# A change to a kernel

A Trainium2 kernel in raw Bass. Each change is traced through the code before it is run; then its result is given, and at the end why.

## The inputs

From the reference program:

~~~python
kernel_name = 'mk_recurrent_d1_jaxref_r8_937da6'
~~~

The reference program's inputs, by name, type and shape:

~~~text
L0_attn_x: float32 [8, 1024, 128]
L0_attn_x_proj_w: float32 [64, 128]
L0_attn_dt_proj_w: float32 [128, 32]
L0_attn_dt_proj_b: float32 [128]
L0_attn_A_log: float32 [128, 16]
L0_attn_D: float32 [128]
L0_attn_x_proj_b_w: float32 [64, 128]
L0_attn_dt_proj_b_w: float32 [128, 32]
L0_attn_dt_proj_b_b: float32 [128]
L0_attn_A_b_log: float32 [128, 16]
L0_attn_D_b: float32 [128]
L0_ffn_k0: bool [256, 512]
L0_ffn_k1: bool [512, 512]
L0_ffn_k2: bool [512, 128]
L0_ffn_s0: float32 []
L0_ffn_s1: float32 []
L0_ffn_s2: float32 []
~~~

## The kernel

This version passes the check below. Parts that the changes do not touch are left out, as marked.

~~~python
from contextlib import ExitStack
import concourse.bass as bass
from concourse import mybir
F32 = mybir.dt.float32
F32R = mybir.dt.float32r
U8 = mybir.dt.uint8
ALU = mybir.AluOpType
ACT = mybir.ActivationFunctionType
AX = mybir.AxisListType
P = 128
BANK = 512
EPS = 1e-5
EXP_AND_LN = "natural_log_exp_and_others"
LOG_SLACK = 7e-8
def after(eng, sem, count):
    if isinstance(count, int) and count <= 0:
        return
    eng.wait_ge(sem, count)
def build_scan_and_gate(nc, x, x_proj, dt_proj, dt_bias, A_log, D_skip, k0, k1, k2, scales, out):
    NB, L, D = x.shape
    S = A_log[0].shape[1]
    R = dt_proj[0].shape[1]
    F = k0.shape[1]
    SL = 4
    CH = P // SL
    SETS = S // SL
    BLOCKS = D // CH
    GROUPS = SETS * BLOCKS
    PAIR = 2 * SETS
    UNITS = 2 * GROUPS
    HALVES = L // BANK
    TILES = L // P
    TH = TILES // HALVES
    FM = F // P
    QUADS = 4
    NH = 8
    NCG = 8
    SHARE = 4
    BX_AHEAD = 3
    BELOW = 1 - 2.0 ** -11
    LEAD = 9
    assert D == P and F == BANK and HALVES == 2 and GROUPS == 16
    assert NB > 2 and UNITS % NCG == 0 and UNITS % NH == 0 and QUADS == SHARE == BLOCKS == SETS
    def place(s):
        k = s % GROUPS
        return s // GROUPS, k % PAIR // 2, 2 * (k // PAIR) + k % 2
    def last_use(g):
        return PAIR * (g // 2) + PAIR - 2 + g % 2
    def on_gpsimd(s):
        return s % SHARE == SHARE - 1
    def by_vector(b, s):
        return (UNITS - UNITS // SHARE) * b + s - s // SHARE
    def by_gpsimd(b, s):
        return UNITS // SHARE * b + s // SHARE
    ORDER = ((0, 1, 2, 3), (1, 0, 2, 3))
    U = UNITS
    body = [
        (0, (9, 9, 9, 9), "net1", 2, 0), (0, (10, 10, 10, 10), "net1", 3, 0), (0, (11, 11, 12, 12), "net2", 0, 0),
        (0, (13, 14), "net0", 1, 1), (0, (14, 15), "net0", 0, 1), (0, (15, 16), "net0", 2, 1), (0, (16, 17), "net0", 3, 1),
        (1, (17,), "turn", 0, 0), (1, (17,), "turn", 0, 1), (1, (18,), "delta", 0, 0), (1, (19,), "delta", 0, 1),
        (0, (20, 20, 20, 20), "net1", 0, 1), (0, (21, 21, 21, 21), "net1", 1, 1), (1, (21, 22), "BC", 0, 0),
        (1, (22, 23), "BC", 0, 1), (1, (23,), "log", 0, 0), (1, (23,), "log", 0, 1),
        (0, (24, 24, 24, 24), "net1", 2, 1), (0, (25, 25, 25, 25), "net1", 3, 1), (0, (26, 26, 27, 27), "net2", 0, 1),
        (1, (28, 29), "net0", 0, 0), (1, (29, 30), "net0", 1, 0), (1, (30, 31), "net0", 2, 0), (1, (31, U), "net0", 3, 0),
        (1, (U + 1,), "delta", 1, 0), (1, (U + 2,), "delta", 1, 1), (1, (U + 3, U + 3, U + 3, U + 4), "net1", 0, 0),
        (0, (U + 5,), "store", 0, 0), (0, (U + 5,), "store", 0, 1), (1, (U + 5, U + 6), "BC", 1, 0),
        (1, (U + 6, U + 7), "BC", 1, 1), (1, (U + 7,), "log", 1, 0), (1, (U + 7,), "log", 1, 1),
        (1, (U + 8, U + 8, U + 8, U + 8), "net1", 1, 0)]
    AT = dict(
        statistics=9, u_1=10, aggregate=10, rough_rstd=11, inverse=11, normalise=(13, 16),
        exp_0=20, small_0=21, constants=21, store_bc_0=24, log1p_0=23, softplus_0=24, u_0=27, silu=28,
        gate_y=U + 3, exp_1=U + 4, small_1=U + 5, skip_term=U + 6, softplus_1=U + 8, store_bc_1=U + 8)
    start = [(1, {"net0": tuple(min(u, UNITS - 2) for u in units), "BC": (25, 25) if units[0] < U else units}
              .get(step, units), step, arg, half) for ahead, units, step, arg, half in body if ahead == 1]
    start.sort(key=lambda part: part[1][0])
    end = [step for step in body if step[0] == 0]
    SETUP = 3
    FIRST_CONSTANTS = 27
    with ExitStack() as ctx:
        def sb(name, shape, dt=F32):
            return ctx.enter_context(nc.sbuf_tensor(name, shape, dt))
        def sem(name):
            return ctx.enter_context(nc.semaphore(name))
        ident = sb("ident", [P, P])
        select = sb("select", [P, SETS, P], F32R)
        gather = sb("gather", [P, CH])
        minus_ident = sb("minus_ident", [P, P], F32R)
        skip_diag = sb("skip_diag", [P, P])
        w0 = sb("w0", [P, F])
        w1 = sb("w1", [P, FM, F], F32R)
        w2 = sb("w2", [P, FM, D])
        w_delta = sb("w_delta", [D, 2, D])
        w_bc = sb("w_bc", [D, 2, P])
        neg_A = sb("neg_A", [P, 2, GROUPS])
        a_in = sb("a_in", [P, 2, GROUPS])
        bias_dt = sb("bias_dt", [D, 2])
        skips = sb("skips", [D, 3])
# ... lines 98 to 120 left out
        small = sb("small", [D, L])
        delta = sb("delta", [D, L])
        pos = sb("pos", [D, L])
        u = sb("u", [D, L])
        bc = sb("bc", [P, L])
        bc_rows = nc.dram_tensor("bc_rows", [2, 2 * S, L], F32).ap()
        bc_parts = sb("bc_parts", [P, L], F32R)
        d_rep = sb("d_rep", [P, BLOCKS, L])
        u_rep = sb("u_rep", [P, BLOCKS, L])
        B_sb = sb("B_sb", [P, SETS // 2, L])
        C_rep = sb("C_rep", [P, SETS, L])
        h = sb("h", [P, NH, L])
        ch = sb("ch", [P, NCG, L])
        first = h[:, NH - 1, :]
        xp_sb = first[0:R + 2 * S, 0:2 * D].rearrange("w (d c) -> w d c", d=2)
# ... lines 136 to 140 left out
        a_sc = third[0:BLOCKS, 0:2 * CH * S].rearrange("g (d t p) -> g d t p", d=2, t=SETS)
        k_in = ch[:, NCG - 1, :].bitcast(U8)
        k1_in = k_in[:, 0:FM * F].rearrange("p (t n) -> p t n", n=F)
        k0_in = k_in[:, FM * F:(FM + 2) * F].rearrange("p (t n) -> p t n", n=F)
        k2_in = k_in[:, (FM + 2) * F:(FM + 2) * F + FM * D].rearrange("p (t n) -> p t n", n=D)
        decay = ctx.enter_context(nc.psum_tensor("decay", [P, HALVES, BANK], F32))
        B_rep = ctx.enter_context(nc.psum_tensor("B_rep", [P, L], F32))
        y = ctx.enter_context(nc.psum_tensor("y", [P, L], F32))
        work = [ctx.enter_context(nc.psum_tensor(f"work{n}", [P, BANK], F32)) for n in range(2)]
# ... lines 150 to 179 left out
        delta_ready = sem("delta_ready")
        u_ready = sem("u_ready")
        bc_stored = sem("bc_stored")
        d_rep_loaded = [sem(f"d_rep_loaded{n}") for n in range(BLOCKS)]
        u_rep_loaded = [sem(f"u_rep_loaded{n}") for n in range(BLOCKS)]
# ... lines 185 to 200 left out
        ch_ready = sem("ch_ready")
        summed = sem("summed")
        gated_ready = sem("gated_ready")
        out_ready = sem("out_ready")
        def cols(half):
            return slice(half * BANK, (half + 1) * BANK)
        def steps(s, k):
            half = k if s < GROUPS else HALVES - 1 - k
            return half, slice(half * BANK, (half + 1) * BANK)
        def taken(i, ahead, units, step, arg, half):
            b = i + ahead
            if step == "net0":
                return h1_lo_ready, FM * (HALVES * b + half) + ORDER[half].index(arg) + 1
            if step == "net1":
                return h2_ready, FM * (HALVES * b + half) + arg + 1
            if step in ("delta", "BC", "log"):
                return {"delta": z_taken, "BC": bc_ready, "log": log1p_ready}[step], \
                    HALVES * (2 * b + arg) + half + 1
            return {"turn": xnT_ready, "net2": net_out, "store": out_ready}[step], HALVES * b + half + 1
        class Section:
            def __init__(self, steps, first, per_batch=0):
                self.steps, self.first, self.per_batch = steps, first, per_batch
            def parts(self, unit, i):
                for p, (ahead, units, step, arg, half) in enumerate(self.steps):
                    for t, u in enumerate(units):
                        if u == unit:
                            yield i + ahead, step, arg, half, (self.first + p) % 2, p, t
            def results(self, unit, i):
                for p, (ahead, units, step, arg, half) in enumerate(self.steps):
                    if units[-1] == unit:
                        n = self.first + p
                        yield p, i + ahead, step, arg, half, n % 2, n // 2 + i * (self.per_batch // 2)
            def halfway(self, unit, i):
                for p, (ahead, units, step, arg, half) in enumerate(self.steps):
                    if step in ("net0", "BC") and units[0] == unit:
                        yield p, i + ahead, step, arg, half, (self.first + p) % 2
        assert len(body) % 2 == 0
        opening = Section(start, SETUP)
        looped = Section(body, SETUP + len(start), len(body))
        closing = Section(end, SETUP + len(start) + (NB - 1) * len(body))
        def bank_free(eng, sec, i, p):
            if p >= 2:
                after(eng, *taken(i, *sec.steps[p - 2]))
            elif sec is opening:
                after(eng, setup_taken[(SETUP + p) % 2], 1 + p)
            else:
                after(eng, *taken(i - 1, *body[p - 2]))
        block = ctx.enter_context(nc.Block())
        @block.sync
        def _(sp):
            def load_x(b):
                after(sp, xnT_ready, HALVES * b)
                sp.dma_start(x_in[:], x[b].rearrange("(j p) d -> p j d", p=P)).then_inc(x_loaded, 16)
            def load_residual(b):
                after(sp, moved, 16 * (1 + HALVES) * b)
                sp.dma_start(x_res[:], x[b].rearrange("(j p) d -> p j d", p=P)).then_inc(moved, 16)
            def store_bc(b, d):
                after(sp, bc_ready, HALVES * (2 * b + d + 1))
                sp.dma_start(bc_rows[d], bc[2 * S * d:2 * S * (d + 1), :]).then_inc(bc_stored, 16)
            def spread_block(rep, source, g, loaded):
                for r in range(SL):
                    sp.dma_start(rep[r:P:SL, g, :], source[g * CH:(g + 1) * CH, :]).then_inc(loaded[g], 16)
            def spread_set(rep, slot, d, row, loaded):
                sp.dma_start(rep[:, slot, :], bc_rows[d, row:row + SL, :].unsqueeze(0).to_broadcast([CH, SL, L]))\
                    .then_inc(loaded[slot], 16)
            def load_first_blocks(b, d):
                after(sp, delta_ready, 2 * b + d + 1)
                for g in range(2):
                    spread_block(d_rep, delta, g, d_rep_loaded)
            def load_first_u(b, d):
                after(sp, u_ready, 2 * b + d + 1)
                for g in range(2):
                    spread_block(u_rep, u, g, u_rep_loaded)
            def load_second_block(phase, d, g):
                after(sp, a_ready[HALVES - 1], GROUPS * (phase - 1) + last_use(g) + 1)
                spread_block(d_rep, delta, g, d_rep_loaded)
            def load_second_u(b, d, g):
                pb, s = (b, last_use(g)) if d else (b - 1, GROUPS + last_use(g))
                if on_gpsimd(s):
                    after(sp, bx_gpsimd_ready, by_gpsimd(pb, s) + 1)
                else:
                    after(sp, bx_ready, by_vector(pb, s) + 1)
                spread_block(u_rep, u, g, u_rep_loaded)
            def load_sets(phase, d, t):
                after(sp, ch_ready, GROUPS * (phase - 1) + GROUPS - PAIR + 2 * t + 2)
                spread_set(C_rep, t, d, S + t * SL, C_rep_loaded)
                if t % 2 == 0:
                    spread_set(B_sb, t // 2, d, (t + 1) * SL, B_sb_loaded)
            def store(b):
                for half in range(HALVES):
                    after(sp, out_ready, HALVES * b + half + 1)
                    sp.dma_start(out[b, half * BANK:(half + 1) * BANK, :].rearrange("(j p) d -> p j d", p=P),
                                 x_res[:, half * TH:(half + 1) * TH, :]).then_inc(moved, 16)
            load_x(0)
            for d in range(2):
                sp.dma_start(xp_sb[:, d, :], x_proj[d]).then_inc(proj_loaded, 16)
                sp.dma_start(dt_sb[:, d, :], dt_proj[d]).then_inc(proj_loaded, 16)
                sp.dma_start(a_nat[:, d, :], A_log[d].rearrange("(g c) s -> g (c s)", c=CH)).then_inc(proj_loaded, 16)
            for d in range(2):
                sp.dma_start(bias_dt[:, d:d + 1], dt_bias[d].rearrange("(p a) -> p a", a=1)).then_inc(small_loaded, 16)
                sp.dma_start(skips[:, d:d + 1], D_skip[d].rearrange("(p a) -> p a", a=1)).then_inc(small_loaded, 16)
            for n in range(3):
                sp.dma_start(s_in[:, n:n + 1], scales[n].partition_broadcast(P)).then_inc(small_loaded, 16)
            sp.dma_start(k0_in, k0.rearrange("(t p) n -> p t n", p=P)).then_inc(nets_loaded, 16)
            sp.dma_start(k1_in, k1.rearrange("(t p) n -> p t n", p=P)).then_inc(nets_loaded, 16)
            sp.dma_start(k2_in, k2.rearrange("(t p) n -> p t n", p=P)).then_inc(nets_loaded, 16)
            def units(i, now=True, following=True, more=True):
                for s in range(LEAD, UNITS + LEAD):
                    for d in range(2):
                        b = i + 1 - d
                        if not (now if d else following):
                            continue
                        k = s - GROUPS * (1 - d)
                        opening = not now
                        if opening:
                            continue
                        if k == 10:
                            load_first_blocks(b, d)
                        if s == (AT["u_1"] + 1 if d else AT["u_0"] + 1):
                            load_first_u(b, d)
                        for t in range(SETS):
                            if k == 11 + 2 * t:
                                load_sets(2 * b + d, d, t)
                    if opening:
                        if s == AT["u_0"] + 1:
                            load_first_blocks(0, 0)
                            load_first_u(0, 0)
                            store_bc(0, 0)
                            sp.wait_ge(bc_stored, 16)
                            for t in range(SETS):
                                spread_set(C_rep, t, 0, S + t * SL, C_rep_loaded)
                                if t % 2 == 0:
                                    spread_set(B_sb, t // 2, 0, (t + 1) * SL, B_sb_loaded)
                            for g in range(2, BLOCKS):
                                spread_block(d_rep, delta, g, d_rep_loaded)
                                spread_block(u_rep, u, g, u_rep_loaded)
                    elif s - GROUPS in (0, 1) or following and s - UNITS in (0, 1):
                        g = 2 + s % 2
                        d = 1 if s < UNITS else 0
                        b = i if d else i + 1
                        if now or d == 0:
                            load_second_block(2 * b + d, d, g)
                            load_second_u(b, d, g)
                    if s == AT["u_1"] + 3 and now:
                        load_residual(i)
                    if s == AT["normalise"][1] + 4 and following and more:
                        load_x(i + 2)
                    if s == AT["store_bc_0"] and following and now:
                        store_bc(i + 1, 0)
                    if s == AT["store_bc_1"] and following:
                        store_bc(i + 1, 1)
                    if s == UNITS + 7 and now:
                        store(i)
            units(-1, now=False)
            with sp.Fori(0, NB - 2) as i:
                units(i)
            units(NB - 2, more=False)
            units(NB - 1, following=False)
            sp.wait_ge(moved, 16 * (1 + HALVES) * NB)
        @block.gpsimd
        def _(pool):
# ... lines 362 to 366 left out
            pool.memset(flat, 0.0).then_inc(select_built, 1)
            for n in range(QUADS):
                pool.wait_ge(select_built, n + 1)
                pool.affine_select(out=flat.rearrange("k (t c s) -> k t c s", t=SETS, s=SL),
# ... lines 371 to 374 left out
            def inverse(b):
                after(pool, rough_ready, b + 1)
                pool.tensor_tensor(square[:], rough[:], rough[:], ALU.mult).then_inc(newton_step, 1)
                after(pool, newton_step, 5 * b + 1)
                pool.tensor_tensor(square[:], square[:], half_var[:], ALU.mult).then_inc(newton_step, 1)
                after(pool, newton_step, 5 * b + 2)
                pool.tensor_tensor(square[:], square[:], one_and_half[:], ALU.add).then_inc(newton_step, 1)
                after(pool, newton_step, 5 * b + 3)
                pool.tensor_tensor(rstd[:], square[:], rough[:], ALU.mult).then_inc(newton_step, 1)
                after(pool, newton_step, 5 * b + 4)
                pool.tensor_tensor(shift[:], neg_mean[:], rstd[:], ALU.mult).then_inc(newton_step, 1)
            def small_log1p(phase):
                after(pool, slope_ready, phase + 1)
                pool.tensor_tensor(small[:], small[:], ez[:], ALU.mult).then_inc(small_ready, 1)
            def softplus(b, d):
                after(pool, log1p_ready, HALVES * (2 * b + d + 1))
                after(pool, u_ready, 2 * b + d)
                for g in range(BLOCKS):
                    after(pool, d_rep_loaded[g], 16 * SL * (2 * b + d))
                pool.tensor_tensor(delta[:], small[:], pos[:], ALU.add).then_inc(delta_ready, 1)
            def input_term(b, s):
                d, t, g = place(s)
                if s % PAIR == SHARE - 1:
                    after(pool, u_rep_loaded[g], 16 * SL * (2 * b + d + 1))
                if s % GROUPS < PAIR:
                    after(pool, B_sb_loaded[t // 2], 16 * (2 * b + d + 1))
                after(pool, ch_ready, UNITS * b + s - NH + 1)
                pool.tensor_tensor(h[:, s % NH, :], u_rep[:, g, :], B_sb[:, t // 2, :], ALU.mult)\
                    .then_inc(bx_gpsimd_ready, 1)
            def times_C(b, s, followed):
                n = UNITS * b + s
                d, t, g = place(s)
                after(pool, scanned[HALVES - 1], n + 1)
                after(pool, summed, UNITS // QUADS * b + (s - NCG) // QUADS + 1)
                if s % GROUPS < PAIR and s % 2 == 0:
                    after(pool, C_rep_loaded[t], 16 * (2 * b + d + 1))
                if s % GROUPS == GROUPS - PAIR + 1 and followed:
                    after(pool, bc_stored, 16 * (2 * b + d + 2))
                pool.tensor_tensor(ch[:, s % NCG, :], h[:, s % NH, :], C_rep[:, t, :], ALU.mult)\
                    .then_inc(ch_ready, 1)
            def units(i, first, last, now=True, following=True):
                for s in range(first, last):
                    if (now and s <= UNITS) or (following and s > UNITS):
                        times_C(*((i, s - 1) if s <= UNITS else (i + 1, s - 1 - UNITS)), s <= GROUPS or following)
                    if s == AT["inverse"] and following:
                        inverse(i + 1)
                    m = s + BX_AHEAD
                    if on_gpsimd(m) and ((now and m < UNITS) or (following and m >= UNITS)):
                        input_term(*((i, m) if m < UNITS else (i + 1, m - UNITS)))
                    if s == AT["small_0"] and following and now:
                        small_log1p(2 * (i + 1))
                    if s == AT["softplus_0"] and following and now:
                        softplus(i + 1, 0)
                    if s == AT["small_1"] and following:
                        small_log1p(2 * (i + 1) + 1)
                    if s == AT["softplus_1"] and following:
                        softplus(i + 1, 1)
            units(-1, LEAD, UNITS + LEAD, now=False)
            with pool.Fori(0, NB - 1) as i:
                units(i, LEAD, UNITS + LEAD)
            units(NB - 1, LEAD, UNITS + 1, following=False)
        @block.scalar
        def _(act):
            act.preload_act_table_set(EXP_AND_LN)
            def finish_constants():
                act.wait_ge(sign_step, 5)
                act.wait_ge(setup_taken[1], 1)
                act.activation(neg_A[:], a_in[:], ACT.Exp).then_inc(act_step, 1)
                act.wait_ge(act_step, 1)
                act.mul(neg_A[:], neg_A[:], -1.0).then_inc(act_step, 1)
                act.mul(s_net[:, 2:3], s_in[:, 2:3], 1.0).then_inc(act_step, 1)
                act.wait_ge(act_step, 3)
                act.wait_ge(select_built, 1 + QUADS)
                act.copy(select[:].rearrange("k t p -> k (t p)"), ch[:, 0, 0:SETS * P]).then_inc(const_ready, 1)
                act.wait_ge(const_ready, 1)
            def decay_half(b, s, k):
                n = UNITS * b + s
                d, t, g = place(s)
                at = t * BLOCKS + g
                if t == 0:
                    after(act, d_rep_loaded[g], 16 * SL * (2 * b + d + 1))
                after(act, scanned[k], n)
                act.activation(decay[:, k, :], d_rep[:, g, steps(s, k)[1]], ACT.Exp, scale=neg_A[:, d, at:at + 1])\
                    .then_inc(a_ready[k], 1)
            def evacuate(b, step, arg, half, bank, use):
                after(act, work_full[bank], use + 1)
                src = work[bank]
                if step == "turn":
                    after(act, u_ready, 2 * b)
                    act.copy(xnT[:, cols(half)], src[:]).then_inc(xnT_ready, 1)
                elif step == "delta":
                    phase = 2 * b + arg
                    after(act, delta_ready, phase)
                    after(act, small_ready, phase)
                    act.activation(ez[:, cols(half)], src[:], ACT.Abs, bias=bias_dt[:, arg:arg + 1])
                    act.activation(pos[:, cols(half)], src[:], ACT.Relu, bias=bias_dt[:, arg:arg + 1])\
                        .then_inc(z_taken, 1)
                elif step == "BC":
                    rows = slice(4 * S * arg + 2 * S, 4 * S * (arg + 1))
                    act.copy(bc_parts[rows, cols(half)], src[rows, :]).then_inc(bc_ready, 1)
                elif step == "net0":
                    act.activation(h1_lo[:, arg, :], src[:], ACT.Relu, scale=sign[:, 0:1]).then_inc(h1_lo_ready, 1)
                elif step == "net1":
                    act.activation(h2[:, arg, :], src[:], ACT.Relu, scale=s_net[:, 1:2]).then_inc(h2_ready, 1)
                elif step == "net2":
                    act.copy(gate[:, cols(half)], src[:]).then_inc(net_out, 1)
                elif step == "store":
                    act.copy(x_res[:, half * TH:(half + 1) * TH, :], src[:].rearrange("p (j d) -> p j d", d=D))\
                        .then_inc(out_ready, 1)
            def high_bc(b, arg, half, bank):
                after(act, bc_full, HALVES * (2 * b + arg) + half + 1)
                after(act, B_rep_ready, UNITS // 2 * b + GROUPS // 2 * (arg - 1))
                rows = slice(4 * S * arg, 4 * S * arg + 2 * S)
                act.copy(bc_parts[rows, cols(half)], work[bank][rows, :])
                after(act, bc_stored, 16 * (2 * b + arg - 1))
                rows = slice(2 * S * arg, 2 * S * (arg + 1))
                act.copy(bc[rows, cols(half)], work[bank][rows, :])\
                    .then_inc(bc_high_ready, 1)
            def high_h1(b, arg, half, bank):
                after(act, net0_full, FM * (HALVES * b + half) + ORDER[half].index(arg) + 1)
                act.activation(h1_hi[:, arg, :], work[bank][:], ACT.Relu, scale=s_net[:, 0:1])\
                    .then_inc(h1_hi_ready, 1)
            def high_part(b, step, arg, half, bank):
                {"net0": high_h1, "BC": high_bc}[step](b, arg, half, bank)
            def silu(b):
                after(act, net_out, HALVES * (b + 1))
                act.activation(gate[:], gate[:], ACT.Silu, scale=s_net[:, 2:3]).then_inc(gate_ready, 1)
                act.preload_act_table_set(EXP_AND_LN)
            def rough_rstd(b):
                after(act, moments_ready, b + 1)
                act.activation(rough[:], moments[:, :, 1], ACT.Ln, bias=eps[:, 0:1]).then_inc(log_var_ready, 1)
                after(act, log_var_ready, b + 1)
                act.activation(half_var[:], moments[:, :, 1], ACT.Identity, scale=-0.5, bias=half_eps[:, 0:1])
                act.activation(neg_mean[:], moments[:, :, 0], ACT.Identity, scale=-1.0)
                act.activation(rough[:], rough[:], ACT.Exp, scale=-0.5).then_inc(rough_ready, 1)
            def normalise(b, half):
                after(act, newton_step, 5 * (b + 1))
                for j in range(half * TH, (half + 1) * TH):
                    last = act.activation(x_in[:, j, :], x_in[:, j, :], ACT.Identity, scale=rstd[:, j:j + 1],
                                          bias=shift[:, j:j + 1])
                last.then_inc(xn_ready, 1)
            def exp_of(phase):
                after(act, z_taken, HALVES * (phase + 1))
                act.activation(ez[:], ez[:], ACT.Exp, scale=-1.0).then_inc(e_ready, 1)
                after(act, e_ready, phase + 1)
                after(act, delta_ready, phase)
                act.activation(small[:], ez[:], ACT.Identity, scale=-0.5, bias=1.0).then_inc(slope_ready, 1)
            def log_half(phase, half, bank):
                after(act, e_ready, phase + 1)
                act.activation(work[bank][:], ez[:, cols(half)], ACT.Ln, bias=1.0).then_inc(work_full[bank], 1)
            def units(i, sec, first, last, now=True, following=True):
                for s in range(first, last):
                    if (now and s <= UNITS) or (following and s > UNITS):
                        decay_half(*((i, s - 1) if s <= UNITS else (i + 1, s - 1 - UNITS)), 1)
                    if (now and s < UNITS) or (following and s >= UNITS):
                        decay_half(*((i, s) if s < UNITS else (i + 1, s - UNITS)), 0)
                    first_parts = {p: part for p, *part in sec.halfway(s, i)}
                    for p, b, step, arg, half, bank, use in sec.results(s, i):
                        if p in first_parts:
                            high_part(*first_parts.pop(p))
                        if step == "log":
                            bank_free(act, sec, i, p)
                            log_half(2 * b + arg, half, bank)
                        else:
                            evacuate(b, step, arg, half, bank, use)
                    for part in first_parts.values():
                        high_part(*part)
                    if s == AT["silu"] and now:
                        silu(i)
                    if s == AT["rough_rstd"] and following:
                        rough_rstd(i + 1)
                        if not now:
                            act.wait_ge(small_loaded, 16 * 7)
                    for half in range(HALVES):
                        if s == AT["normalise"][half] and following and now:
                            normalise(i + 1, half)
                    if s == AT["exp_0"] and following:
                        exp_of(2 * (i + 1))
                    if s == AT["constants"] and not now:
                        finish_constants()
                    if s == AT["exp_1"] and following:
                        exp_of(2 * (i + 1) + 1)
# ... lines 557 to 561 left out
        def _(dve):
# ... lines 563 to 571 left out
            def statistics(b):
                after(dve, x_loaded, 16 * (b + 1))
                for j in range(TILES):
                    last = dve.bn_stats(stats[:, j, :], x_in[:, j, :])
                last.then_inc(stats_ready, 1)
            def aggregate():
                for j in range(TILES):
                    last = dve.bn_aggr(moments[:, j, :], stats[:, j, :])
                last.then_inc(moments_ready, 1)
            def prepare_projections():
                dve.wait_ge(work_full[0], 1)
                for d in range(2):
                    src = work[0][:, d * (R + 2 * S) + R:(d + 1) * (R + 2 * S)]
                    last = dve.tensor_copy(w_bc[:, d, :].rearrange("p (n r) -> p n r", r=2 * S),
                                           src.unsqueeze(1).to_broadcast([D, QUADS, 2 * S]))
                last.then_inc(setup_taken[0], 1)
                dve.wait_ge(work_full[1], 1)
                dve.tensor_copy(a_in[:].rearrange("p d g -> p (d g)"), work[1][:, 2 * D:2 * D + 2 * GROUPS])
                dve.tensor_copy(dtT.rearrange("r d m -> r (d m)"), work[1][0:R, 0:2 * D])\
                    .then_inc(setup_taken[1], 1)
            def normalise_first():
                dve.wait_ge(newton_step, 5)
                for j in range(TILES):
                    last = dve.tensor_scalar(x_in[:, j, :], x_in[:, j, :], rstd[:, j:j + 1], shift[:, j:j + 1],
                                             ALU.mult, ALU.add)
                last.then_inc(xn_ready, HALVES)
            def finish_weights():
# ... lines 599 to 628 left out
                dve.tensor_scalar(minus_ident[:].rearrange("p (n r) -> p n r", r=2 * S),
                                  ones.unsqueeze(1).to_broadcast([P, QUADS, 2 * S]), -1.0, None, ALU.mult)\
                    .then_inc(minus_ready, 1)
            def first_softplus():
                dve.wait_ge(slope_ready, 1)
                dve.tensor_tensor(small[:], small[:], ez[:], ALU.mult).then_inc(small_ready, 1)
            def last_of_first_softplus():
                dve.wait_ge(log1p_ready, HALVES)
                dve.tensor_tensor(delta[:], small[:], pos[:], ALU.add).then_inc(delta_ready, 1)
            def log1p(phase, half, bank, use):
                after(dve, small_ready, phase + 1)
                after(dve, work_full[bank], use + 1)
                dve.scalar_tensor_tensor(out=small[:, cols(half)], in0=work[bank][:], scalar=-LOG_SLACK,
                                         in1=small[:, cols(half)], op0=ALU.add, op1=ALU.max).then_inc(log1p_ready, 1)
            def delta_times_x(b, d):
                after(dve, delta_ready, 2 * b + d + 1)
                after(dve, xnT_ready, HALVES * (b + 1))
                for g in range(BLOCKS):
                    after(dve, u_rep_loaded[g], 16 * SL * (2 * b + d))
                dve.tensor_tensor(u[:], delta[:], xnT[:], ALU.mult).then_inc(u_ready, 1)
            def input_term(b, s):
                d, t, g = place(s)
                if t == 0:
                    after(dve, u_rep_loaded[g], 16 * SL * (2 * b + d + 1))
                if s % 2 == 0:
                    after(dve, B_rep_ready, UNITS // 2 * b + s // 2 + 1)
                after(dve, ch_ready, UNITS * b + s - NH + 1)
                dve.tensor_tensor(h[:, s % NH, :], u_rep[:, g, :], B_rep[:], ALU.mult).then_inc(bx_ready, 1)
            def scan(b, s, k):
                n = UNITS * b + s
                half, t = steps(s, k)
                into = h[:, s % NH, t]
                a = decay[:, k, :]
                if s >= GROUPS:
                    into, a = h[:, s % NH, (half + 1) * BANK - 1:(half * BANK or None) and half * BANK - 1:-1], \
                        decay[:, k, ::-1]
                after(dve, a_ready[k], n + 1)
                if k == 0:
                    if on_gpsimd(s):
                        after(dve, bx_gpsimd_ready, by_gpsimd(b, s) + 1)
                    else:
                        after(dve, bx_ready, by_vector(b, s) + 1)
                    initial = 0.0
                else:
                    after(dve, scanned[0], n + 1)
                    edge = BANK - 1 if s < GROUPS else BANK
                    initial = h[:, s % NH, edge:edge + 1]
                dve.tensor_tensor_scan(into, a, into, initial, ALU.mult, ALU.add).then_inc(scanned[k], 1)
            def gate_y(b):
                after(dve, summed, UNITS // QUADS * (b + 1))
                after(dve, gate_ready, b + 1)
                dve.tensor_tensor(gate[:], y[:], gate[:], ALU.mult).then_inc(gated_ready, 1)
            def units(i, sec, first, last, now=True, following=True):
                for s in range(first, last):
                    if s == AT["aggregate"] and following:
                        after(dve, stats_ready, i + 2)
                        after(dve, xn_ready, HALVES * (i + 1))
                    if not on_gpsimd(s) and ((now and s < UNITS) or (following and s >= UNITS)):
                        input_term(*((i, s) if s < UNITS else (i + 1, s - UNITS)))
                    if (now and s <= UNITS) or (following and s > UNITS):
                        scan(*((i, s - 1) if s <= UNITS else (i + 1, s - 1 - UNITS)), 1)
                    if (now and s < UNITS) or (following and s >= UNITS):
                        scan(*((i, s) if s < UNITS else (i + 1, s - UNITS)), 0)
                    if s == AT["statistics"] and following:
                        statistics(i + 1)
                    if s == AT["aggregate"] and following:
                        aggregate()
                        if not now:
                            prepare_projections()
                    if s == AT["inverse"] and not now:
                        normalise_first()
                        finish_weights()
                    if s == AT["log1p_0"] and not now:
                        first_softplus()
                    for p, b, step, arg, half, bank, use in sec.results(s, i):
                        if step == "log":
                            log1p(2 * b + arg, half, bank, use)
                    if s == AT["log1p_0"] and not now:
                        last_of_first_softplus()
                    if s == AT["u_0"] and following:
                        delta_times_x(i + 1, 0)
                    if s == AT["u_1"] and now:
                        delta_times_x(i, 1)
                    if s == AT["gate_y"] and now:
                        gate_y(i)
            units(-1, opening, LEAD, UNITS + LEAD, now=False)
            with dve.Fori(0, NB - 1) as i:
                units(i, looped, LEAD, UNITS + LEAD)
            units(NB - 1, closing, LEAD, UNITS + LEAD, following=False)
        @block.tensor
        def _(pe):
# ... lines 720 to 722 left out
            W = R + 2 * S
# ... lines 724 to 728 left out
            for d in range(2):
                for t in range(SETS):
                    at = 2 * D + d * GROUPS + t * BLOCKS
                    last = pe.transpose(work[1][:, at:at + BLOCKS], a_sc[:, d, t, :], ident[0:BLOCKS, 0:BLOCKS])
            last.then_inc(work_full[1], 1)
            pe.wait_ge(setup_taken[0], 1)
            pe.wait_ge(setup_taken[1], 1)
            for d in range(2):
                last = pe.matmul(work[0][:, d * D:(d + 1) * D], xp_sb[0:R, d, :], dtT[:, d, :],
                                 start=True, stop=True)
            last.then_inc(work_full[0], 1)
            def replicate_B(b, s):
                d, t, g = place(s)
                rows = slice(4 * S * d, 4 * S * (d + 1))
                if s % GROUPS == 0:
                    after(pe, bc_ready, HALVES * (2 * b + d + 1))
                after(pe, bx_ready, by_vector(b, s))
                for half in range(HALVES):
                    last = pe.matmul(B_rep[:, cols(half)], select[rows, t, :], bc_parts[rows, cols(half)],
                                     start=True, stop=True)
                last.then_inc(B_rep_ready, 1)
            def sum_states(b, s):
                n = UNITS * b + s
                after(pe, ch_ready, n + 1)
                for half in range(HALVES):
                    for m in range(s - QUADS + 1, s + 1):
                        g = place(m)[2]
                        last = pe.matmul(y[g * CH:(g + 1) * CH, cols(half)], gather[:], ch[:, m % NCG, cols(half)],
                                         start=False, stop=(s == UNITS - 1), skip_group_check=True)
                last.then_inc(summed, 1)
            def skip_term(b):
                after(pe, gated_ready, b)
                for half in range(HALVES):
                    pe.matmul(y[:, cols(half)], skip_diag[:], xnT[:, cols(half)], start=True, stop=False,
                              skip_group_check=True)
            def background(b, step, arg, half, bank, t):
                dst = work[bank]
                if step == "turn":
                    after(pe, xn_ready, HALVES * b + half + 1)
                    for j in range(TH):
                        last = pe.transpose(dst[:, j * P:(j + 1) * P], x_in[:, half * TH + j, :], ident[:])
                elif step == "delta":
                    if arg == 0 and half == 0:
                        after(pe, xnT_ready, HALVES * (b + 1))
                    last = pe.matmul(dst[:], w_delta[:, arg, :], xnT[:, cols(half)], start=True, stop=True)
                elif step == "BC":
                    n = HALVES * (2 * b + arg) + half + 1
                    if t == 0:
                        pe.matmul(dst[:], w_bc[:, arg, :], xnT[:, cols(half)], start=True, stop=True)\
                            .then_inc(bc_full, 1)
                        return
                    rows = slice(4 * S * arg, 4 * S * arg + 2 * S)
                    after(pe, bc_high_ready, n)
                    last = pe.matmul(dst[:], minus_ident[rows, :], bc_parts[rows, cols(half)], start=False,
                                     stop=True, skip_group_check=True)
                elif step == "net0":
                    n = FM * (HALVES * b + half) + ORDER[half].index(arg) + 1
                    if t == 0:
                        pe.matmul(dst[:], w0[:, arg * P:(arg + 1) * P], xnT[:, cols(half)], start=True, stop=True)\
                            .then_inc(net0_full, 1)
                        return
                    after(pe, h1_hi_ready, n)
                    last = pe.matmul(dst[:], minus_sign[:], h1_hi[:, arg, :], start=False, stop=True,
                                     skip_group_check=True)
                elif step == "net1":
                    if t == 0 and arg == 0:
                        after(pe, h1_lo_ready, FM * (HALVES * b + half + 1))
                    for part in (h1_hi, h1_lo):
                        last = pe.matmul(dst[:], w1[:, t, arg * P:(arg + 1) * P], part[:, t, :],
                                         start=(t == 0 and part is h1_hi), stop=(t == FM - 1 and part is h1_lo))
                    if t < FM - 1:
                        return
                elif step == "net2":
                    if t == 0:
                        after(pe, h2_ready, FM * (HALVES * b + half + 1))
                    last = pe.matmul(dst[:], w2[:, t, :], h2[:, t, :], start=(t == 0), stop=(t == FM - 1))
                    if t < FM - 1:
                        return
                elif step == "store":
                    after(pe, moved, 16 * (1 + HALVES) * b + 16)
                    pe.matmul(dst[:], ident[:], x_res[:, half * TH:(half + 1) * TH, :].rearrange("p j d -> p (j d)"),
                              start=True, stop=False, skip_group_check=True)
                    after(pe, gated_ready, b + 1)
                    for j in range(TH):
                        at = (half * TH + j) * P
                        last = pe.matmul(dst[:, j * P:(j + 1) * P], gate[:, at:at + P], ident[:], start=False, stop=True,
                                         skip_group_check=True)
                last.then_inc(work_full[bank], 1)
            def units(i, sec, first, last, now=True, following=True):
                for s in range(first, last):
                    if s % 2 == 0 and ((now and s < UNITS) or (following and s >= UNITS)):
                        replicate_B(*((i, s) if s < UNITS else (i + 1, s - UNITS)))
                    if s % QUADS == 3 and (now and s - 4 < UNITS or following and s - 4 >= UNITS):
                        sum_states(*((i, s - 4) if s - 4 < UNITS else (i + 1, s - 4 - UNITS)))
                    if s == AT["skip_term"] and following:
                        skip_term(i + 1)
                    if s == AT["softplus_0"] and not now:
                        pe.wait_ge(minus_ready, 1)
                    if s == FIRST_CONSTANTS and not now:
                        pe.wait_ge(dve_step, 6)
                        pe.wait_ge(sign_step, 6)
                        pe.wait_ge(const_ready, 1)
                        pe.wait_ge(gather_ready, 1)
                    for b, step, arg, half, bank, p, t in sec.parts(s, i):
                        if step == "log":
                            continue
                        if t == 0:
                            bank_free(pe, sec, i, p)
                        background(b, step, arg, half, bank, t)
            units(-1, opening, LEAD, UNITS + LEAD, now=False)
            with pe.Fori(0, NB - 1) as i:
                units(i, looped, LEAD, UNITS + LEAD)
            units(NB - 1, closing, LEAD, UNITS + LEAD, following=False)
_PAIRS = ("x_proj", "dt_proj", "dt_bias", "A_log", "D_skip")
def kernel(**inputs):
    import numpy as np
    import concourse.bacc as bacc
    from concourse.bass_utils import run_bass_kernel_spmd
    a = {k: np.ascontiguousarray(v) for k, v in inputs.items()}
    arrays = {
        "x": a["L0_attn_x"],
        "x_proj0": a["L0_attn_x_proj_w"], "x_proj1": a["L0_attn_x_proj_b_w"],
        "dt_proj0": a["L0_attn_dt_proj_w"], "dt_proj1": a["L0_attn_dt_proj_b_w"],
        "dt_bias0": a["L0_attn_dt_proj_b"], "dt_bias1": a["L0_attn_dt_proj_b_b"],
        "A_log0": a["L0_attn_A_log"], "A_log1": a["L0_attn_A_b_log"],
        "D_skip0": a["L0_attn_D"], "D_skip1": a["L0_attn_D_b"],
        "k0": a["L0_ffn_k0"], "k1": a["L0_ffn_k1"],
        "k2": a["L0_ffn_k2"],
# ... lines 857 to 860 left out
    ap = {n: nc.dram_tensor(f"in_{n}", v.shape, mybir.dt.from_np(v.dtype), kind="ExternalInput").ap()
          for n, v in arrays.items()}
    out = nc.dram_tensor("out", a["L0_attn_x"].shape, F32, kind="ExternalOutput").ap()
# ... lines 864 to 868 left out
~~~

## The check

Each version is built for the chip and then run in the instruction-level simulator with its race detector on. The run must end, and the outputs must be finite and agree with the reference within bounds. A version can fail by a data race, a semaphore race, a deadlock, NaN or inf, wrong values, a read of memory that it has not written, or a refusal by the build. The simulator fills memory that was never written with NaN and refuses most reads of bytes that still belong to an earlier tile.

## Change 1, to the kernel above

~~~diff
--- before.py
+++ after.py
@@ -59,19 +59,20 @@
         (0, (13, 14), "net0", 1, 1), (0, (14, 15), "net0", 0, 1), (0, (15, 16), "net0", 2, 1), (0, (16, 17), "net0", 3, 1),
         (1, (17,), "turn", 0, 0), (1, (17,), "turn", 0, 1), (1, (18,), "delta", 0, 0), (1, (19,), "delta", 0, 1),
         (0, (20, 20, 20, 20), "net1", 0, 1), (0, (21, 21, 21, 21), "net1", 1, 1), (1, (21, 22), "BC", 0, 0),
-        (1, (22, 23), "BC", 0, 1), (1, (23,), "log", 0, 0), (1, (23,), "log", 0, 1),
-        (0, (24, 24, 24, 24), "net1", 2, 1), (0, (25, 25, 25, 25), "net1", 3, 1), (0, (26, 26, 27, 27), "net2", 0, 1),
+        (0, (22, 22, 22, 22), "net1", 2, 1), (1, (23,), "log", 0, 0), (1, (23,), "log", 0, 1), (1, (24, 25), "BC", 0, 1),
+        (0, (25, 25, 25, 25), "net1", 3, 1), (0, (26, 26, 27, 27), "net2", 0, 1),
         (1, (28, 29), "net0", 0, 0), (1, (29, 30), "net0", 1, 0), (1, (30, 31), "net0", 2, 0), (1, (31, U), "net0", 3, 0),
-        (1, (U + 1,), "delta", 1, 0), (1, (U + 2,), "delta", 1, 1), (1, (U + 3, U + 3, U + 3, U + 4), "net1", 0, 0),
-        (0, (U + 5,), "store", 0, 0), (0, (U + 5,), "store", 0, 1), (1, (U + 5, U + 6), "BC", 1, 0),
-        (1, (U + 6, U + 7), "BC", 1, 1), (1, (U + 7,), "log", 1, 0), (1, (U + 7,), "log", 1, 1),
-        (1, (U + 8, U + 8, U + 8, U + 8), "net1", 1, 0)]
+        (1, (U + 1,), "delta", 1, 0), (1, (U + 2,), "delta", 1, 1), (1, (U + 3, U + 4), "BC", 1, 0),
+        (1, (U + 4, U + 4, U + 4, U + 4), "net1", 0, 0), (1, (U + 5, U + 6), "BC", 1, 1),
+        (0, (U + 6,), "store", 0, 0), (0, (U + 6,), "store", 0, 1), (1, (U + 7,), "log", 1, 0),
+        (1, (U + 7,), "log", 1, 1), (1, (U + 8, U + 8, U + 8, U + 8), "net1", 1, 0)]
     AT = dict(
         statistics=9, u_1=10, aggregate=10, rough_rstd=11, inverse=11, normalise=(13, 16),
-        exp_0=20, small_0=21, constants=21, store_bc_0=24, log1p_0=23, softplus_0=24, u_0=27, silu=28,
-        gate_y=U + 3, exp_1=U + 4, small_1=U + 5, skip_term=U + 6, softplus_1=U + 8, store_bc_1=U + 8)
-    start = [(1, {"net0": tuple(min(u, UNITS - 2) for u in units), "BC": (25, 25) if units[0] < U else units}
-              .get(step, units), step, arg, half) for ahead, units, step, arg, half in body if ahead == 1]
+        exp_0=20, small_0=21, constants=24, store_bc_0=26, log1p_0=23, softplus_0=24, u_0=27, silu=28,
+        gate_y=U + 3, exp_1=U + 5, small_1=U + 6, skip_term=U + 5, softplus_1=U + 8, store_bc_1=U + 8)
+    start = [(1, {"net0": ((U, U), (U, U + 1), (U + 1, U + 1), (U + 2, U + 2))[arg],
+                  "BC": (24 + half, 24 + half) if arg == 0 else units}.get(step, units), step, arg, half)
+             for ahead, units, step, arg, half in body if ahead == 1]
     start.sort(key=lambda part: part[1][0])
     end = [step for step in body if step[0] == 0]
     SETUP = 3
@@ -282,7 +283,7 @@
                     after(sp, bx_ready, by_vector(pb, s) + 1)
                 spread_block(u_rep, u, g, u_rep_loaded)
             def load_sets(phase, d, t):
-                after(sp, ch_ready, GROUPS * (phase - 1) + GROUPS - PAIR + 2 * t + 2)
+                after(sp, ch_ready, GROUPS * (phase - 1) + GROUPS - PAIR + 2 * max(t, 1) + 2)
                 spread_set(C_rep, t, d, S + t * SL, C_rep_loaded)
                 if t % 2 == 0:
                     spread_set(B_sb, t // 2, d, (t + 1) * SL, B_sb_loaded)
@@ -319,12 +320,16 @@
                         if s == (AT["u_1"] + 1 if d else AT["u_0"] + 1):
                             load_first_u(b, d)
                         for t in range(SETS):
-                            if k == 11 + 2 * t:
+                            if k == max(13, 11 + 2 * t):
                                 load_sets(2 * b + d, d, t)
                     if opening:
                         if s == AT["u_0"] + 1:
-                            load_first_blocks(0, 0)
-                            load_first_u(0, 0)
+                            after(sp, delta_ready, 1)
+                            spread_block(d_rep, delta, 0, d_rep_loaded)
+                            after(sp, u_ready, 1)
+                            spread_block(u_rep, u, 0, u_rep_loaded)
+                            spread_block(d_rep, delta, 1, d_rep_loaded)
+                            spread_block(u_rep, u, 1, u_rep_loaded)
                             store_bc(0, 0)
                             sp.wait_ge(bc_stored, 16)
                             for t in range(SETS):
@@ -405,10 +410,10 @@
                 n = UNITS * b + s
                 d, t, g = place(s)
                 after(pool, scanned[HALVES - 1], n + 1)
-                after(pool, summed, UNITS // QUADS * b + (s - NCG) // QUADS + 1)
+                after(pool, summed, UNITS // 2 * b + (s - NCG) // 2 + 1)
                 if s % GROUPS < PAIR and s % 2 == 0:
                     after(pool, C_rep_loaded[t], 16 * (2 * b + d + 1))
-                if s % GROUPS == GROUPS - PAIR + 1 and followed:
+                if s % GROUPS == GROUPS - PAIR + 3 and followed:
                     after(pool, bc_stored, 16 * (2 * b + d + 2))
                 pool.tensor_tensor(ch[:, s % NCG, :], h[:, s % NH, :], C_rep[:, t, :], ALU.mult)\
                     .then_inc(ch_ready, 1)
@@ -675,7 +680,7 @@
                     initial = h[:, s % NH, edge:edge + 1]
                 dve.tensor_tensor_scan(into, a, into, initial, ALU.mult, ALU.add).then_inc(scanned[k], 1)
             def gate_y(b):
-                after(dve, summed, UNITS // QUADS * (b + 1))
+                after(dve, summed, UNITS // 2 * (b + 1))
                 after(dve, gate_ready, b + 1)
                 dve.tensor_tensor(gate[:], y[:], gate[:], ALU.mult).then_inc(gated_ready, 1)
             def units(i, sec, first, last, now=True, following=True):
@@ -751,7 +756,7 @@
                 n = UNITS * b + s
                 after(pe, ch_ready, n + 1)
                 for half in range(HALVES):
-                    for m in range(s - QUADS + 1, s + 1):
+                    for m in (s - 1, s):
                         g = place(m)[2]
                         last = pe.matmul(y[g * CH:(g + 1) * CH, cols(half)], gather[:], ch[:, m % NCG, cols(half)],
                                          start=False, stop=(s == UNITS - 1), skip_group_check=True)
@@ -818,8 +823,6 @@
                 for s in range(first, last):
                     if s % 2 == 0 and ((now and s < UNITS) or (following and s >= UNITS)):
                         replicate_B(*((i, s) if s < UNITS else (i + 1, s - UNITS)))
-                    if s % QUADS == 3 and (now and s - 4 < UNITS or following and s - 4 >= UNITS):
-                        sum_states(*((i, s - 4) if s - 4 < UNITS else (i + 1, s - 4 - UNITS)))
                     if s == AT["skip_term"] and following:
                         skip_term(i + 1)
                     if s == AT["softplus_0"] and not now:
@@ -835,6 +838,8 @@
                         if t == 0:
                             bank_free(pe, sec, i, p)
                         background(b, step, arg, half, bank, t)
+                    if s % 2 == 1 and (now and s - 4 < UNITS or following and s - 4 >= UNITS):
+                        sum_states(*((i, s - 4) if s - 4 < UNITS else (i + 1, s - 4 - UNITS)))
             units(-1, opening, LEAD, UNITS + LEAD, now=False)
             with pe.Fori(0, NB - 1) as i:
                 units(i, looped, LEAD, UNITS + LEAD)
~~~

### Trace

1. Hunks in order.
 - `body`: net1(2,1) to unit 22, BC(0,1) to (24,25), BC(1,0) to (U+3,U+4), net1(0,0) to U+4, BC(1,1) to (U+5,U+6), stores to U+6. Touches `work` banks and step parity.
 - `AT`: constants 24, store_bc_0 26, exp_1 U+5, small_1 U+6, skip_term U+5. `start`: new units for net0 and BC.
 - `load_sets`: threshold uses `max(t, 1)`, issued at k=13 at the earliest.
 - Opening loads on sp: d_rep and u_rep blocks interleaved.
 - `times_C`: `summed` counts pairs; the `bc_stored` wait moves from local index 9 to 11.
 - `gate_y`: waits `UNITS // 2 * (b + 1)`.
 - `sum_states`: two units per call; called at odd s, after the background steps.

2. Body length and parity. The entries number 3+4+4+3+4+2+4+3+2+3+2 = 34, so `len(body) % 2 == 0` holds. Late indices are: p13 BC(0,0), p14 net1(2,1), p15 and p16 logs, p17 BC(0,1), p18 net1(3,1), p26 BC(1,0), p27 net1(0,0), p28 BC(1,1), p29 and p30 stores, p31 and p32 logs, p33 net1(1,0). The last two remain log(1,1) and net1(1,0), which is what `taken(i - 1, *body[p - 2])` needs across an iteration edge.

3. Can one bank be overwritten early? p15 waits for p13's `bc_ready` and p16 for p14's `h2_ready`, both on scalar, whose evacuations at 22 precede. p17 waits for p15's `log1p_ready`, given by vector at 23. At unit 38 PE does BC(1,1) second part, then store 0 (waits for p27) and store 1 (waits for p28's `bc_ready`). Scalar at 38 evacuates p28, p29, p30 in that order. No wait points back along its own queue.

4. Opening order. Start has 20 entries. After the sort: turn, turn, delta, delta, log, log, BC(0,0) at (24,24), BC(0,1) at (25,25), net0(0) (32,32), net0(1) (32,33), net0(2) (33,33), delta(1,0), net0(3) (34,34), delta(1,1), BC(1,0), net1, BC(1,1), log, log, net1. The final two match `body[-2]` and `body[-1]`. Indexing the four-tuple by `arg` is evaluated for every step, and every arg is at most 3.

5. Does net0 in the opening interlock? At 32 PE issues p8 t0, then p8 t1 waiting for `h1_hi_ready` 1, then p9 t0. Scalar at 32 pops p8's high part, evacuates p8, then serves p9's high part from the leftovers. At 33 PE does p9 t1, p10 t0 (freed by p8), p10 t1, delta (freed by p9). Scalar evacuates p9, does p10's high part and p10, then delta. The `h1_lo_ready` counts 1 to 4 follow ORDER[0]. Consistent.

6. Constants at 24. Scalar handles BC(0,0) first, then `finish_constants`, which waits `sign_step` 5, `setup_taken[1]` and `select_built`. BC(0,0) needs PE past `pe.wait_ge(minus_ready, 1)`, given by vector at the end of `finish_weights`. Would that function wait for a scalar constant? Most of it is left out, so that is not settled. The printed consumers are later: PE waits for `const_ready` at 27, select serves replicate_B at 32, neg_A serves decay at 32. The staging in `ch[:, 0, ...]` is overwritten only by times_C(0,0) at unit 33, which waits for a scan fed by a later decay on scalar.

7. Pair sums at the edges. The condition `s % 2 == 1` with s-4 gives, in the opening, s=37 and 39: units 1 and 3 of batch 0. In the loop s=9 gives 5, s=35 gives 31, s=37 and 39 give 1 and 3 of the next batch. Closing ends at s=35 with 31. Every unit is covered once and each batch adds 16 = `UNITS // 2`.

8. ch slot reuse. times_C(s) waits `16*b + (s-8)//2 + 1`. For s=8 that is 16b+1, pair (0,1); for s=27 it is 16b+10, pair (18,19); for s=0 of batch 1 it is 16-3 = 13, pair (24,25). For s=7 in batch 0 it is 0, skipped. Pair (18,19) is summed by PE at unit 23 while pool asks at 28. PE at 23 needs only `ch_ready` 20, so no cycle.

9. y across batches. `skip_term` at 37 comes before the new end-of-unit sum_states at 37, so start=True clears both banks before units 0 and 1 add. It waits `gated_ready` b, so the DVE read of y is finished; the Trainium skill's PSUM page makes TensorE and VectorE in one bank a collision, and this wait separates them. The clear hits no open sum, since sum 31 ran at 35. skip_diag is covered by the waits at 27. The pair's outputs land in 32-partition blocks as formerly.

10. gate_y at 35 and PE. Vector waits for sum 31, now after BC(1,0) t=0 at PE 35. That step waits for delta(1,0)'s `z_taken`, scalar at 33, which needs pool's softplus at 24. Nothing there needs vector beyond 35. PE's stores at 38 then need `gated_ready`, produced at 35.

11. bc_rows and load_sets. times_C at local index 11 waits `16*(2b+d+2)`, then raises the count to 12 in that phase; load_sets for t=0,1 waits `16*(phase-1)+8+2+2` = 12. So no spread is issued before the new rows land. C_rep slot 0's last use is index 9, slot 1's index 11, both within 12. Slot 0 of B_sb holds t=1, last read by input term 11, whose result scan 11 consumed before times_C(11).

12. Does that wait deadlock? times_C(27) at pool 28 needs store (i+1,0), sp unit 26. That needs BC(0,1), scalar 25, after log at 23. Of sp's earlier waits, those of load_sets at 13, 13, 15, 17, of the second blocks at 16, 17 and of load_x at 20 concern progress before unit 20. The d=0 loads are at s=29 to 33, after the store. times_C(11) needs store (i,1), issued at unit 40 of the previous trip, after BC(1,1) at 38. Input term 19, pool unit 16, waits for loads released by times_C(11) at pool 12. Closed.

13. exp_1 and logs. z parts come at 33 and 34, exp at 37, small product at 38, logs at 39, softplus at 40. Scalar's `exp_of` keeps `delta_ready` and `z_taken`; log1p keeps `small_ready`. Buffers ez and small keep their old readers' waits.

14. BC reuse. high_bc(b,0) waits `B_rep_ready` 16b-8, so the d=0 rows have been read; for arg 1 it waits 16b, met at PE unit 30. `bc` waits `bc_stored` 16*(2b+arg-1), the previous store of the same rows. Unaffected by the moves.

15. Opening sp. delta_ready 1, block 0, u_ready 1, u block 0, then block 1 of each: every block still has four DMAs and the count 64 is awaited whole.

16. Weighing. No printed line yields a fault. The riskiest access is the spread from bc_rows with the moved wait, closed by index 11 raising ch_ready to exactly 12. The remaining doubt is the left-out part of `finish_weights` beside the later constants. The forecast is a pass.

Verdict before the run: it passes the check (chance of passing: 83 in 100).

### Result

The version passed the check. It also gave the right result on a Trainium2 chip.

## Why change 1 passed

A near version deadlocked:

~~~text
DeadlockException: Deadlock detected!
simulate(): machine quiescent with 23 timeline(s) still parked — deadlock:
  Core 0: ACT waits for PE, PE waits for ACT.
  The program has branches, so an instruction said to be still to come may never run.
  Core 0: ACT is stuck at I-1014 (EventSemaphore, just before kernel.py:474): work_full0 (Sem115) is 7 and must be >= 9. PE I-2676 (Matmult, kernel.py:778) would add 1, but PE is stuck at it; 28 more instructions would add to it.
[cut]
~~~

From that version to this one:

~~~diff
--- before.py
+++ after.py
@@ -70,6 +70,6 @@
         statistics=9, u_1=10, aggregate=10, rough_rstd=11, inverse=11, normalise=(13, 16),
         exp_0=20, small_0=21, constants=24, store_bc_0=26, log1p_0=23, softplus_0=24, u_0=27, silu=28,
-        gate_y=U + 3, exp_1=U + 5, small_1=U + 6, skip_term=U + 6, softplus_1=U + 8, store_bc_1=U + 8)
-    start = [(1, {"net0": (U, U + 1) if arg == 0 else (U + 1, U + 2) if arg == 1 else (U + 2, U + 3),
+        gate_y=U + 3, exp_1=U + 5, small_1=U + 6, skip_term=U + 5, softplus_1=U + 8, store_bc_1=U + 8)
+    start = [(1, {"net0": ((U, U), (U, U + 1), (U + 1, U + 1), (U + 2, U + 2))[arg],
                   "BC": (24 + half, 24 + half) if arg == 0 else units}.get(step, units), step, arg, half)
              for ahead, units, step, arg, half in body if ahead == 1]
~~~

The weak place is the opening schedule of `work`. A part may enter a bank only when the part two places earlier has been evacuated (`after(eng, *taken(i, *sec.steps[p - 2]))`), and PE is held at that wait in order, so the earlier part's last step must not come later on PE. This rule comes from the code.

In the near version net0(2) and net0(3) had units (34, 35). After the sort, net0(2) is p11 and delta(1,1) at 34 is p13, in the same bank. PE at 34 would wait for net0(2)'s `h1_lo_ready`, whose second matmul PE issues only at 35. Scalar at 34 waits for p13 in `evacuate`: n = 3 + 13 = 16, use 8, count 9. The count stands at 7, since p11 would give the eighth. That is the message's "is 7 and must be >= 9"; the stuck matmul is likely p13.

Here the tuple `((U, U), (U, U + 1), (U + 1, U + 1), (U + 2, U + 2))[arg]` puts net0(2) at p10, finished at 33, and delta(1,0) at p11. p13 then waits for p11's `z_taken`, given at 33.

`skip_term=U + 5` also keeps the start=True matmuls ahead of the sum at the end of unit 37; at U + 6 they would follow it and lose it (not run).

The trace in hindsight. The forecast was right. Steps 4 and 5 carry it: the sorted order and the interlock at units 32 and 33. Step 5 stops before unit 34, where the near version hung, so p12 and p13 were never traced; p12 is freed by p10 and p13 by p11, both taken at 33. Step 9 closed the skip_term order correctly.

Step 12, "The d=0 loads are at s=29 to 33, after the store": true of `load_sets` and of the second blocks at s = 32 and 33. `load_first_u` for d=0 comes at s = 28, outside that range but after the store. `load_first_blocks` for d=0 comes at k == 10, so s = 26, ahead of that unit's `store_bc`; it waits only for `delta_ready`, so nothing locks.

Step 6 rested on the left-out part of `finish_weights`; the passing run settles that doubt for deadlock.

To carry over. When steps that alternate between two banks are rescheduled and re-sorted, check for each part that the part two places earlier ends before it in the issuing engine's order, through every unit up to the last moved part.
